# Layer norm, then causal attention gated by a SiLU feed-forward, with residual

A Trainium2 kernel in Tile, and a series of changes to it. Each change is traced through the code, then its result is given.

The kernel normalizes each batch, keeps its transpose in `xnT`, and splits the fp32 operands of its projections and attention products into a float32r high part and a low remainder whose three products sum in PSUM. A loop over 64 steps, ordered by group, batch and head, computes scores on TensorE, adds the mask and takes the row extreme on VectorE, and exponentiates on ScalarE. The weights of one head are turned by `turn_p` through 32×32 transposes and a DRAM round trip, split by `split_p` and multiplied with the values by `attend_last` one step later. Output projections of two-head groups accumulate in the DRAM tiles `acc_d`, and a second part computes the feed-forward gate, choosing a shorter product when the weights have no low bits. Tile derives the semaphores and the slots from the reads and writes of each tile.

## The reference

~~~python
import numpy as np
import jax
import jax.numpy as jnp
def _softmax(x, axis=-1):
    return jax.nn.softmax(x, axis=axis)
def _gelu(x):
    return jax.nn.gelu(x, approximate=True)
def _silu(x):
    return jax.nn.silu(x)
def _sigmoid(x):
    return jax.nn.sigmoid(x)
def _layernorm(x, axis=-1, eps=1e-05):
    m = jnp.mean(x, axis=axis, keepdims=True)
    v = jnp.var(x, axis=axis, keepdims=True)
    return (x - m) / jnp.sqrt(v + eps)
def _scatter_add(tgt, idx, src, axis=0):
    return tgt.at[idx].add(src)
def _segment_sum(src, seg, n):
    return jax.ops.segment_sum(src, seg, n)
kernel_name = 'mk_recurrent_d1_jaxref_r4_cca3bb'
def setup_inputs(seed: int=0):
    np.random.seed(seed)
    _w = jnp.asarray
    def _L0_attn_setup():
        import jax, jax.numpy as jnp
        import numpy as np
        BATCH, SEQ, D_MODEL, N_HEADS, D_HEAD = (2, 512, 512, 16, 128)
        ATTN_SCALE = np.sqrt(D_HEAD).astype(np.float32)
        IGNORE = jnp.float32(-100000.0)
        key = jax.random.key(seed)
        ks = jax.random.split(key, 5)
        init = 1.0 / np.sqrt(D_MODEL)
        return {'x': jax.random.normal(ks[0], (BATCH, SEQ, D_MODEL), jnp.float32), 'W_Q': jax.random.normal(ks[1], (N_HEADS, D_MODEL, D_HEAD), jnp.float32) * init, 'W_K': jax.random.normal(ks[2], (N_HEADS, D_MODEL, D_HEAD), jnp.float32) * init, 'W_V': jax.random.normal(ks[3], (N_HEADS, D_MODEL, D_HEAD), jnp.float32) * init, 'W_O': jax.random.normal(ks[4], (N_HEADS, D_HEAD, D_MODEL), jnp.float32) * init, 'b_Q': jnp.zeros((N_HEADS, D_HEAD), jnp.float32), 'b_K': jnp.zeros((N_HEADS, D_HEAD), jnp.float32), 'b_V': jnp.zeros((N_HEADS, D_HEAD), jnp.float32), 'b_O': jnp.zeros((D_MODEL,), jnp.float32)}
    _L0_attn_in = _L0_attn_setup()
    def _L0_ffn_setup():
        import jax, jax.numpy as jnp
        import numpy as np
        HIDDEN = 512
        INTER = 1408
        B, S = (2, 512)
        def _ternary(key, shape):
            return jax.random.randint(key, shape, -1, 2).astype(jnp.float32)
        key = jax.random.key(seed)
        ks = jax.random.split(key, 7)
        x = jax.random.normal(ks[0], (B, S, HIDDEN), dtype=jnp.float32)
        gate_w = _ternary(ks[1], (INTER, HIDDEN))
        up_w = _ternary(ks[2], (INTER, HIDDEN))
        down_w = _ternary(ks[3], (HIDDEN, INTER))
        gate_s = jax.random.uniform(ks[4], (INTER,), minval=0.01, maxval=0.1, dtype=jnp.float32)
        up_s = jax.random.uniform(ks[5], (INTER,), minval=0.01, maxval=0.1, dtype=jnp.float32)
        down_s = jax.random.uniform(ks[6], (HIDDEN,), minval=0.01, maxval=0.1, dtype=jnp.float32)
        return {'x': x, 'gate_w': gate_w, 'up_w': up_w, 'down_w': down_w, 'gate_s': gate_s, 'up_s': up_s, 'down_s': down_s}
    _L0_ffn_in = _L0_ffn_setup()
    _d = {'L0_attn_x': _L0_attn_in['x'], 'L0_attn_W_Q': _L0_attn_in['W_Q'], 'L0_attn_W_K': _L0_attn_in['W_K'], 'L0_attn_W_V': _L0_attn_in['W_V'], 'L0_attn_W_O': _L0_attn_in['W_O'], 'L0_attn_b_Q': _L0_attn_in['b_Q'], 'L0_attn_b_K': _L0_attn_in['b_K'], 'L0_attn_b_V': _L0_attn_in['b_V'], 'L0_attn_b_O': _L0_attn_in['b_O'], 'L0_ffn_gate_w': _L0_ffn_in['gate_w'], 'L0_ffn_up_w': _L0_ffn_in['up_w'], 'L0_ffn_down_w': _L0_ffn_in['down_w'], 'L0_ffn_gate_s': _L0_ffn_in['gate_s'], 'L0_ffn_up_s': _L0_ffn_in['up_s'], 'L0_ffn_down_s': _L0_ffn_in['down_s']}
    _x0 = _d['L0_attn_x']
    _d['L0_attn_x'] = jax.random.normal(jax.random.fold_in(jax.random.key(seed), 1), (4, 512, 512), dtype=_x0.dtype)
    del _x0
    return _d
def reference(L0_attn_x, L0_attn_W_Q, L0_attn_W_K, L0_attn_W_V, L0_attn_W_O, L0_attn_b_Q, L0_attn_b_K, L0_attn_b_V, L0_attn_b_O, L0_ffn_gate_w, L0_ffn_up_w, L0_ffn_down_w, L0_ffn_gate_s, L0_ffn_up_s, L0_ffn_down_s):
    def _L0_attn_ref(x, W_Q, W_K, W_V, W_O, b_Q, b_K, b_V, b_O):
        import jax, jax.numpy as jnp
        import numpy as np
        BATCH, SEQ, D_MODEL, N_HEADS, D_HEAD = (2, 512, 512, 16, 128)
        ATTN_SCALE = np.sqrt(D_HEAD).astype(np.float32)
        IGNORE = jnp.float32(-100000.0)
        q = jnp.einsum('bpd,hde->bphe', x, W_Q) + b_Q
        k = jnp.einsum('bpd,hde->bphe', x, W_K) + b_K
        v = jnp.einsum('bpd,hde->bphe', x, W_V) + b_V
        scores = jnp.einsum('bqhe,bkhe->bhqk', q, k) / ATTN_SCALE
        S = x.shape[1]
        causal = jnp.tril(jnp.ones((S, S), bool))
        scores = jnp.where(causal, scores, IGNORE)
        attn = jax.nn.softmax(scores, axis=-1)
        z = jnp.einsum('bkhe,bhqk->bqhe', v, attn)
        out = jnp.einsum('bqhe,hed->bqd', z, W_O) + b_O
        return out
    def _L0_ffn_ref(x, gate_w, up_w, down_w, gate_s, up_s, down_s):
        import jax, jax.numpy as jnp
        import numpy as np
        HIDDEN = 512
        INTER = 1408
        B, S = (2, 512)
        def _ternary(key, shape):
            return jax.random.randint(key, shape, -1, 2).astype(jnp.float32)
        b, s, h = x.shape
        xf = x.reshape(b * s, h)
        g = jnp.einsum('th,ih->ti', xf, gate_w) * gate_s
        u = jnp.einsum('th,ih->ti', xf, up_w) * up_s
        hdn = jax.nn.silu(g) * u
        out = jnp.einsum('ti,hi->th', hdn, down_w) * down_s
        return out.reshape(b, s, -1)
    x = L0_attn_x
    xn = _layernorm(x, axis=-1)
    s = _L0_attn_ref(xn, L0_attn_W_Q, L0_attn_W_K, L0_attn_W_V, L0_attn_W_O, L0_attn_b_Q, L0_attn_b_K, L0_attn_b_V, L0_attn_b_O)
    g = _silu(_L0_ffn_ref(xn, L0_ffn_gate_w, L0_ffn_up_w, L0_ffn_down_w, L0_ffn_gate_s, L0_ffn_up_s, L0_ffn_down_s))
    x = x + s * g
    return x
_drawn_inputs = setup_inputs
def setup_inputs(seed=0):
    import zlib
    import numpy as np
    out = dict(_drawn_inputs(seed))
    spreads = {'L0_attn_b_Q': (0.0, 0.315),
     'L0_attn_b_K': (0.0, 0.8),
     'L0_attn_b_V': (0.0, 0.1),
     'L0_attn_b_O': (0.0, 0.1)}
    factors = {}
    for name, (base, spread) in spreads.items():
        noise = np.random.default_rng([zlib.crc32(name.encode()), seed]).standard_normal(out[name].shape)
        drawn = base * np.exp(spread * noise) if base else spread * noise
        out[name] = jnp.asarray(drawn.astype(out[name].dtype))
    for name, factor in factors.items():
        out[name] = (out[name] * factor).astype(out[name].dtype)
    return out
~~~

## The kernel

This version passes the check below.

~~~python
import math
from contextlib import ExitStack
import concourse.bass as bass
import concourse.tile as tile
from concourse import mybir
from concourse.bass import ts
from concourse.masks import make_causal_mask, make_identity
from concourse._compat import with_exitstack
F32 = mybir.dt.float32
F32R = mybir.dt.float32r
I32 = mybir.dt.int32
AF = mybir.ActivationFunctionType
ALU = mybir.AluOpType
AX = mybir.AxisListType
PSUM = bass.MemoryType.PSUM
P = 128
HG = 2
IGNORE = -100000.0
EPS = 1e-5
BIG = 3.0e38
WARM = 24
LOW_BITS = (1 << 12) - 1
class Split:
    def __init__(self, hi, lo):
        self.hi, self.lo = hi, lo
    def __getitem__(self, at):
        return Split(self.hi[at], self.lo[at])
    @property
    def hi32(self):
        return self.hi.bitcast(F32)
@with_exitstack
def kernel_body(
    ctx: ExitStack,
    tc: tile.TileContext,
    x: bass.AP,
    w_q: bass.AP,
    w_k: bass.AP,
    w_v: bass.AP,
    w_o: bass.AP,
    consts: bass.AP,
    b_o: bass.AP,
    gate_w: bass.AP,
    up_w: bass.AP,
    down_w: bass.AP,
    down_s: bass.AP,
    out: bass.AP,
):
    nc = tc.nc
    B, S, D = x.shape
    H, E = w_o.shape[0], w_o.shape[1]
    NF = gate_w.shape[0]
    ND = D // P
    NT = S // P
    NG = H // HG
    SCALE = 1.0 / math.sqrt(E)
    const = ctx.enter_context(tc.tile_pool(name="const", bufs=1))
    keep = ctx.enter_context(tc.tile_pool(name="keep", bufs=1))
    dram = ctx.enter_context(tc.tile_pool(name="dram", bufs=1, space=bass.MemoryType.DRAM))
    xnT = [
        Split(
            keep.tile([P, ND, S], F32R, name=f"xh{b}", tag=f"xh{b}"),
            keep.tile([P, ND, S], F32R, name=f"xl{b}", tag=f"xl{b}"),
        )
        for b in range(B)
    ]
    acc_d = [
        [dram.tile([P, D], F32, name=f"acc{b}_{t}", tag=f"acc{b}_{t}") for t in range(NT)]
        for b in range(B)
    ]
    def mm3(ps, a, b, first, last):
        nc.tensor.matmul(ps, a.hi, b.lo, start=first, stop=False)
        nc.tensor.matmul(ps, a.hi, b.hi, start=False, stop=False)
        nc.tensor.matmul(ps, a.lo, b.hi, start=False, stop=last)
    with ExitStack() as at:
        lnp = at.enter_context(tc.tile_pool(name="lnp", bufs=NT))
        small = at.enter_context(tc.tile_pool(name="small", bufs=8))
        rawp = at.enter_context(tc.tile_pool(name="rawp", bufs=4))
        wqkp = at.enter_context(tc.tile_pool(name="wqkp", bufs=2))
        wvop = at.enter_context(tc.tile_pool(name="wvop", bufs=1))
        qkp = at.enter_context(tc.tile_pool(name="qkp", bufs=1))
        vp = at.enter_context(tc.tile_pool(name="vp", bufs=2 * NT))
        pp = at.enter_context(tc.tile_pool(name="pp", bufs=1))
        zp = at.enter_context(tc.tile_pool(name="zp", bufs=HG + 1))
        ap = at.enter_context(tc.tile_pool(name="ap", bufs=4))
        ps_st = at.enter_context(tc.tile_pool(name="ps_st", bufs=3, space=PSUM))
        ps_mm = at.enter_context(tc.tile_pool(name="ps_mm", bufs=5, space=PSUM))
        x_in = {}
        def load_x(b, t):
            xt = lnp.tile([P, D], F32, name="xt", tag="xt")
            nc.sync.dma_start(out=xt, in_=x[b, ts(t, P), :])
            x_in[b, t] = xt
        ident = const.tile([P, P], F32, name="ident")
        mask = const.tile([P, S], F32, name="mask")
        eps = const.tile([P, 1], F32, name="eps")
        def load_const(src, shape, name):
            t = const.tile(shape, F32, name=name)
            nc.gpsimd.dma_start(out=t, in_=src)
            return t
        load_on = [nc.sync]
        def stage(src, name):
            r = rawp.tile([P, D], F32, name=name, tag="raw")
            load_on[0].dma_start(out=r, in_=src)
            return r
        def split_w(dst, raw):
            nc.scalar.copy(dst.hi, raw)
            nc.gpsimd.tensor_tensor(dst.lo, raw, dst.hi32, ALU.subtract)
        def flat(s):
            return Split(s.hi.rearrange("p c e -> p (c e)"), s.lo.rearrange("p c e -> p (c e)"))
        def weight(pool, shape, name, tag):
            return Split(
                pool.tile(shape, F32R, name=name + "h", tag=tag + "h"),
                pool.tile(shape, F32R, name=name + "l", tag=tag + "l"),
            )
        wq, wk, wv, wo = {}, {}, {}, {}
        pending = []
        def split_pending(n):
            for due, dst, raw in [p for p in pending if p[0] <= n]:
                split_w(dst, raw)
            pending[:] = [p for p in pending if p[0] > n]
        def prepare(due, dst, src, name):
            pending.append((due, dst, stage(src, name)))
        def prepare_qk(h, due, due_k=None):
            for d, src, n, when in ((wq, w_q, "wq", due), (wk, w_k, "wk", due_k or due)):
                d[h] = weight(wqkp, [P, ND, E], f"{n}{h}", n)
                prepare(when, flat(d[h]), src[h].rearrange("p c e -> p (c e)"), f"{n}r{h}")
        def prepare_v(g, due):
            wv[g] = weight(wvop, [P, ND, HG * E], f"wv{g}", "wv")
            half = ND // 2
            for i in range(2):
                c = slice(i * half, (i + 1) * half)
                src = w_v[g][:, c, :].rearrange("p c e -> p (c e)")
                prepare(due, flat(wv[g][:, c, :]), src, f"wvr{g}_{i}")
        def prepare_o(g, due):
            wo[g] = weight(wvop, [P, HG, D], f"wo{g}", "wo")
            for i in range(HG):
                prepare(due, wo[g][:, i, :], w_o[g * HG + i], f"wor{g}_{i}")
        xn_of, lo_of = {}, {}
        mv_of, ln_of = {}, {}
        def ln_stats(b, tt):
            mv = small.tile([P, len(tt), 2], F32, name="mv")
            for k, t in enumerate(tt):
                st = small.tile([P, 6], F32, name="st")
                nc.vector.bn_stats(out=st, in_=x_in[b, t])
                nc.vector.bn_aggr(out=mv[:, k, :], in_=st)
            mv_of[b, tuple(tt)] = mv
        def ln_sd(b, tt):
            mv = mv_of.pop((b, tuple(tt)))
            sd = small.tile([P, len(tt)], F32, name="sd")
            nc.scalar.activation(sd, mv[:, :, 1], AF.Sqrt, bias=eps)
            for k, t in enumerate(tt):
                ln_of[b, t] = mv[:, k, :], sd[:, k : k + 1]
        def table(func):
            nc.scalar.activation(small.tile([P, 1], F32, name="junk"), eps, func)
        def warm_up():
            junk = ps_st.tile([P, NT, P], F32, name="warm", tag="st")
            for k in range(WARM):
                nc.tensor.transpose(junk[:, k % NT, :], ident, ident)
        def ln_normalize(b, t):
            xt = x_in.pop((b, t))
            mv, sd = ln_of.pop((b, t))
            rstd = small.tile([P, 1], F32, name="rstd")
            nc.vector.reciprocal(rstd, sd)
            xn = lnp.tile([P, D], F32, name="xn")
            nc.vector.tensor_scalar(xn, xt, mv[:, 0:1], rstd, ALU.subtract, ALU.mult)
            xn_of[b, t] = xn
        def ln_transpose(b, t):
            xn = xn_of.pop((b, t))
            pool, tag = ((ps_st, "st"), (ps_mm, "mm"))[t % 2]
            tr = pool.tile([P, ND, P], F32, name="tr", tag=tag)
            for c in range(ND):
                nc.tensor.transpose(tr[:, c, :], xn[:, ts(c, P)], ident)
            to = xnT[b][:, :, ts(t, P)]
            nc.scalar.copy(to.hi, tr)
            lo_of[b, t] = lambda: nc.vector.tensor_tensor(to.lo, tr, to.hi32, ALU.subtract)
        def ln_low(b, t):
            lo_of.pop((b, t))()
        v_of = {}
        def project_v(g, b, t):
            ps = ps_mm.tile([P, HG * E], F32, name="psv", tag="mm")
            for c in range(ND):
                mm3(ps, xnT[b][:, c, ts(t, P)], wv[g][:, c, :], c == 0, c == ND - 1)
            v = weight(vp, [P, HG * E], f"v{g}_{b}_{t}", "v")
            nc.scalar.copy(v.hi, ps)
            nc.vector.tensor_tensor(v.lo, ps, v.hi32, ALU.subtract)
            v_of.setdefault((g, b), []).append(v)
        def project(b, h, w, bias, name, parts=1):
            ps = ps_mm.tile([P, S], F32, name="ps" + name, tag="mm")
            q = weight(qkp, [P, S], name, name)
            for k in range(parts):
                at_ = ts(k, S // parts)
                for c in range(ND):
                    mm3(ps[:, at_], w[:, c, :], xnT[b][:, c, at_], c == 0, c == ND - 1)
                yield
                nc.scalar.activation(
                    q.hi[:, at_], ps[:, at_], AF.Identity, bias=bias[:, h : h + 1]
                )
                nc.vector.scalar_tensor_tensor(
                    q.lo[:, at_], ps[:, at_], bias[:, h : h + 1], q.hi32[:, at_],
                    ALU.add, ALU.subtract,
                )
            yield q
        PACK = ((3,), (2, 0), (1,))
        Q = 32
        NQ = P // Q
        NS = NT * (NT + 1) // 2
        row = [t * (t + 1) // 2 * P for t in range(NT)]
        slot = [j * NT - j * (j - 1) // 2 for j in range(NT)]
        def softmax(qT, kT):
            p = pp.tile([P, NS * P], F32, name="p", tag="p")
            of = [p[:, row[t] : row[t] + (t + 1) * P] for t in range(NT)]
            nmax = {}
            for pack in PACK:
                sc = ps_st.tile([P, S], F32, name="sc", tag="st")
                at_ = 0
                where = {}
                for t in pack:
                    n = (t + 1) * P
                    where[t] = sc[:, at_ : at_ + n]
                    mm3(where[t], qT[:, ts(t, P)], kT[:, :n], True, True)
                    at_ += n
                for t in pack:
                    n = (t + 1) * P
                    nmax[t] = small.tile([P, 1], F32, name="nmax", bufs=8)
                    nc.vector.tensor_tensor_reduce(
                        out=of[t],
                        in0=where[t],
                        in1=mask[:, S - n :],
                        scale=-SCALE,
                        scalar=BIG,
                        op0=ALU.add,
                        op1=ALU.min,
                        accum_out=nmax[t],
                    )
            for pack in PACK:
                for t in pack:
                    tot = small.tile([P, 1], F32, name="tot", bufs=8)
                    rtot = small.tile([P, 1], F32, name="rtot", bufs=8)
                    nc.scalar.activation(
                        of[t], of[t], AF.Exp, bias=nmax[t], scale=-1.0, accum_out=tot
                    )
                    nc.vector.reciprocal(rtot, tot)
                    nc.gpsimd.tensor_scalar(of[t], of[t], rtot, 1.0, ALU.mult, ALU.mult)
            return of
        def turn_p(of):
            sq = pp.tile([P, NQ, NS, Q], F32, name="sq", tag="sq")
            for pack in PACK:
                for t in pack:
                    for j in range(0, t + 1, 2):
                        n = min(2, t + 1 - j)
                        s0 = slot[j] + t - j
                        step = slot[j + 1] + t - j - 1 - s0 if n > 1 else 1
                        src = of[t][:, j * P : (j + n) * P]
                        dst = sq[:, :, s0 : s0 + (n - 1) * step + 1 : step, :]
                        nc.vector.transpose(
                            dst.rearrange("p a s i -> p s a i"),
                            src.rearrange("p (s a i) -> p s a i", s=n, i=Q),
                        )
            by_query = dram.tile([NQ, Q, NQ, NS * Q], F32, name="turn", tag="turn", bufs=2)
            nc.sync.dma_start(
                out=by_query.rearrange("b j a s -> (b j) (a s)"),
                in_=sq.rearrange("p a s i -> p (a s i)"),
            )
            raw = pp.tile([P, NQ, NS * Q], F32, name="ptr", tag="ptr", bufs=2)
            for a in range(NQ):
                nc.sync.dma_start(
                    out=raw[ts(a, Q)], in_=by_query[:, :, a, :].rearrange("b j s -> j b s")
                )
            return raw
        def split_p(raw):
            pt = weight(pp, [P, NS, P], "pt", "pt")
            half = NQ // 2
            for k in range(0, NQ, half):
                src = raw[:, k : k + half].rearrange("p b (s i) -> p b s i", i=Q)
                def dst(part):
                    return part[:, :, k * Q : (k + half) * Q].rearrange(
                        "p s (b i) -> p b s i", i=Q
                    )
                nc.scalar.copy(dst(pt.hi), src)
                nc.vector.tensor_tensor(dst(pt.lo), src, dst(pt.hi32), ALU.subtract)
            return pt
        def transpose_p(of):
            pt = weight(pp, [P, NS, P], "pt", "pt")
            pairs = [(j, t) for j in range(NT) for t in range(j, NT)]
            for s0 in range(0, NS, NT):
                n = min(NT, NS - s0)
                tr = ps_st.tile([P, n, P], F32, name="trp", tag="st")
                for k in range(n):
                    j, t = pairs[s0 + k]
                    nc.tensor.transpose(tr[:, k, :], of[t][:, ts(j, P)], ident)
                to = pt[:, s0 : s0 + n, :]
                nc.scalar.copy(to.hi, tr)
                nc.vector.tensor_tensor(to.lo, tr, to.hi32, ALU.subtract)
            return pt
        def attend(h, pt, vs):
            z = ps_mm.tile([P, NT, P], F32, name="z", tag="mm")
            for j in range(NT):
                c = slice(slot[j], slot[j] + NT - j)
                mm3(z[:, j:, :], vs[j][:, ts(h % HG, E)], pt[:, c, :], j == 0, j == NT - 1)
            zT = weight(zp, [P, NT, P], f"z{h}", "z")
            bias = bv_sb[:, h : h + 1]
            nc.scalar.activation(zT.hi, z, AF.Identity, bias=bias)
            nc.vector.scalar_tensor_tensor(zT.lo, z, bias, zT.hi32, ALU.add, ALU.subtract)
            return zT
        acc_in = {}
        def load_acc(g, b, t, a=None):
            if g > 0:
                if a is None:
                    a = ap.tile([P, D], F32, name="a", tag="a")
                nc.scalar.dma_start(out=a, in_=acc_d[b][t])
                acc_in[b, t] = a
        def project_out(g, b, t, zTs):
            ps = ps_mm.tile([P, D], F32, name="pso", tag="mm")
            for i in range(HG):
                mm3(ps, zTs[i][:, t, :], wo[g][:, i, :], i == 0, i == HG - 1)
            if g == 0:
                a = ap.tile([P, D], F32, name="a", tag="a")
                nc.vector.tensor_tensor(a, ps, bo_bc, ALU.add)
            else:
                a = acc_in.pop((b, t))
                nc.vector.tensor_tensor(a, ps, a, ALU.add)
            nc.sync.dma_start(out=acc_d[b][t], in_=a)
        def small_const():
            t = const.tile([P, 3 * H + 2 * NF], F32, name="consts")
            nc.scalar.dma_start(out=t, in_=consts)
            parts, at_ = [], 0
            for n in (H, H, H, NF, NF):
                parts.append(t[:, at_ : at_ + n])
                at_ += n
            return parts
        n_ffn = 3 * NF
        bits = const.tile([P, D], I32, name="bits")
        looks, looking = list(range(n_ffn)), []
        def load_look():
            if looks:
                k = looks.pop(0)
                src = (gate_w, up_w, down_w)[k % 3][k // 3]
                if k % 3 < 2:
                    src = src.rearrange("p c i -> p (c i)")
                raw = lnp.tile([P, D], F32, name=f"look{k}", tag="xt")
                nc.scalar.dma_start(out=raw, in_=src)
                looking.append(raw)
        def look():
            if looking:
                raw = looking.pop(0)
                nc.vector.tensor_tensor(bits, bits, raw.bitcast(I32), ALU.bitwise_or)
        def low_bits():
            nc.vector.tensor_single_scalar(bits, bits, LOW_BITS, ALU.bitwise_and)
            low = const.tile([P, 1], F32, name="low")
            nc.vector.tensor_reduce(low, bits, AX.X, ALU.max)
            return low
        def any_of(low):
            tot = ps_mm.tile([1, 1], F32, name="lows", tag="mm")
            nc.tensor.matmul(tot, low, ones, start=True, stop=True)
            got = const.tile([1, 1], I32, name="inexact")
            nc.vector.tensor_copy(got, tot)
            return got
        with tc.manual_schedule():
            nc.gpsimd.memset(eps, EPS)
            for t in range(NT):
                load_x(0, t)
            prepare_qk(0, -4, -3)
            prepare_v(0, -2)
            bq_sb, bk_sb, bv_sb, gs_sb, us_sb = small_const()
            table(AF.Sqrt)
            make_identity(nc, ident)
            warm_up()
            nc.gpsimd.memset(bits, 0)
            ones = const.tile([P, 1], F32, name="ones")
            nc.gpsimd.memset(ones, 1.0)
            nc.gpsimd.memset(mask, 0.0)
            make_causal_mask(nc, mask[:, S - P :], mask_val=IGNORE / SCALE)
            ln_stats(0, [0])
            ln_sd(0, [0])
            ln_stats(0, [1])
            ln_sd(0, [1])
            ln_normalize(0, 0)
            split_pending(-4)
            ln_transpose(0, 0)
            ln_stats(0, [2])
            ln_sd(0, [2])
            ln_normalize(0, 1)
            ln_low(0, 0)
            split_pending(-3)
            ln_transpose(0, 1)
            ln_low(0, 1)
            q_of = project(0, 0, wq[0], bq_sb, "q", 2)
            k_of = project(0, 0, wk[0], bk_sb, "k", 2)
            next(q_of)
            split_pending(-2)
            prepare_qk(1, -1)
            ln_stats(0, [3])
            ln_sd(0, [3])
            ln_normalize(0, 2)
            ln_transpose(0, 2)
            ln_normalize(0, 3)
            ln_low(0, 2)
            ln_transpose(0, 3)
            next(k_of)
            ln_low(0, 3)
            next(q_of)
            next(k_of)
            split_pending(-1)
            table(AF.Exp)
            qT = next(q_of)
            kT = next(k_of)
            for t in range(NT):
                load_x(1, t)
            bo_bc = load_const(b_o.broadcast_to([P, D]), [P, D], "bo_bc")
            ds_bc = load_const(down_s.broadcast_to([P, D]), [P, D], "ds_bc")
            project_v(0, 0, 0)
            load_on[0] = nc.scalar
            heads = [(g, b, i) for g in range(NG) for b in range(B) for i in range(HG)]
            zs = {}
            inexact, before, raw = None, None, None
            def attend_last(before, pt):
                g, b, i = before
                zs.setdefault((g, b), []).append(attend(g * HG + i, pt, v_of[g, b]))
            for n, (g, b, i) in enumerate(heads):
                h = g * HG + i
                nxt = heads[n + 1] if n + 1 < len(heads) else None
                gb = g * B + b
                prev = divmod(gb - 1, B) if gb > 0 else None
                ln_next = g == 0 and i == 0 and b + 1 < B
                ln_b = None
                if g == 0 and (b, i) == (0, 0):
                    ln_b = 1
                if g == 0 and i == HG - 1 and b + 2 < B:
                    ln_b = b + 2
                def fill(ks):
                    for t in ks:
                        if i == 0 and not (n == 0 and t == 0):
                            project_v(g, b, t)
                        if i == HG - 1 and prev is not None:
                            project_out(*prev, t, zs[prev])
                if n == 1:
                    pt = split_p(raw)
                of = softmax(qT, kT)
                if n > 1:
                    pt = split_p(raw)
                split_pending(n)
                look()
                half = NT // 2 if nxt is not None else NT - 1
                fill(range(0, half))
                if prev is not None:
                    cut = NT // 2 if n + HG < len(heads) else NT - 1
                    for t in range(cut) if i == 0 else range(cut, NT):
                        load_acc(*prev, t)
                if nxt is None:
                    for k, tag in enumerate(("wvh", "wvl")):
                        two = wvop.tile([P, 2, D], F32, name=f"a_last{k}", tag=tag)
                        for t in range(2):
                            load_acc(g, b, 2 * k + t, two[:, t, :])
                per_g = B * HG
                if (b, i) == (0, HG - 1):
                    prepare_o(g, n + 1)
                if g + 1 < NG:
                    if (b, i) == (1, HG - 1):
                        prepare_qk((g + 1) * HG, (g + 1) * per_g - 2)
                    if (b, i) == (2, HG - 1):
                        prepare_v(g + 1, (g + 1) * per_g - 1)
                    if (b, i) == (B - 1, 0):
                        prepare_qk((g + 1) * HG + 1, (g + 1) * per_g - 1)
                if g > 0:
                    load_look()
                if nxt is not None:
                    raw_next = turn_p(of)
                    if ln_b is not None and n != 1:
                        ln_stats(ln_b, range(NT))
                    nh = nxt[0] * HG + nxt[2]
                    *_, qT = project(nxt[1], nh, wq[nh], bq_sb, "q")
                    if n == 0:
                        ln_sd(ln_b, range(NT))
                        table(AF.Exp)
                    if ln_next:
                        for t in range(NT):
                            ln_normalize(b + 1, t)
                if before is not None and n > 2:
                    attend_last(before, pt)
                if nxt is not None:
                    *_, kT = project(nxt[1], nh, wk[nh], bk_sb, "k")
                    raw = raw_next
                if n in (1, 2):
                    attend_last(before, pt)
                if n == 1:
                    ln_stats(ln_b, range(NT))
                if ln_b is not None and n > 0:
                    ln_sd(ln_b, range(NT))
                    table(AF.Exp)
                if ln_next:
                    fill(range(half, NT))
                    for t in range(NT):
                        ln_transpose(b + 1, t)
                        ln_low(b + 1, t)
                    if b + 2 < B:
                        for t in range(NT):
                            load_x(b + 2, t)
                if nxt is None:
                    pt = transpose_p(of)
                if not ln_next:
                    fill(range(half, NT))
                before = g, b, i
                if n == len(heads) - 4:
                    assert not looks and not looking
                    low = low_bits()
                if n == len(heads) - 3:
                    inexact = any_of(low)
            last = (NG - 1, B - 1)
            zs[last].append(attend(H - 1, pt, v_of[last]))
            for t in range(NT):
                project_out(*last, t, zs[last])
    def ffn(exact):
        with ExitStack() as ff:
            fraw = None if exact else ff.enter_context(tc.tile_pool(name="fraw", bufs=2))
            fw = ff.enter_context(tc.tile_pool(name="fw", bufs=6 if exact else 2))
            wdp = ff.enter_context(tc.tile_pool(name="wdp", bufs=1))
            hp = ff.enter_context(tc.tile_pool(name="hp", bufs=NF + 1))
            fp = ff.enter_context(tc.tile_pool(name="fp", bufs=2))
            fa = ff.enter_context(tc.tile_pool(name="fa", bufs=NT if exact else 2))
            ps_g = ff.enter_context(tc.tile_pool(name="ps_g", bufs=2, space=PSUM))
            ps_d = ff.enter_context(tc.tile_pool(name="ps_d", bufs=2, space=PSUM))
            def fsplit(pool, shape, name, tag):
                return Split(
                    pool.tile(shape, F32R, name=name + "h", tag=tag + "h"),
                    pool.tile(shape, F32R, name=name + "l", tag=tag + "l"),
                )
            def fweight(pool, src, name, tag):
                hi = pool.tile([P, D], F32R, name=name + "h", tag=tag + "h")
                if exact:
                    nc.gpsimd.dma_start(out=hi, in_=src)
                    return Split(hi, None)
                lo = pool.tile([P, D], F32R, name=name + "l", tag=tag + "l")
                raw = fraw.tile([P, D], F32, name="r" + name, tag="fraw")
                nc.sync.dma_start(out=raw, in_=src)
                nc.scalar.copy(hi, raw)
                nc.vector.tensor_tensor(lo, raw, hi.bitcast(F32), ALU.subtract)
                return Split(hi, lo)
            def mm(ps, acts, w, weights_stay, first, last):
                pairs = [(acts.lo, w.hi), (acts.hi, w.hi)]
                if not exact:
                    pairs.append((acts.hi, w.lo))
                for k, (a, b) in enumerate(pairs):
                    l, r = (b, a) if weights_stay else (a, b)
                    nc.tensor.matmul(
                        ps, l, r, start=first and k == 0, stop=last and k == len(pairs) - 1
                    )
            wd, hid = {}, {}
            def gate_up(b, f):
                ps = {}
                ws = {}
                for n, src in (("g", gate_w), ("u", up_w)):
                    ws[n] = fweight(fw, src[f].rearrange("p c i -> p (c i)"), f"w{n}{f}", "w" + n)
                if b == 0 and f >= NF // 2:
                    for k in range(2 * (f - NF // 2), min(NF, 2 * (f - NF // 2 + 1))):
                        wd[k] = fweight(wdp, down_w[k], f"wd{k}", f"wd{k}")
                for n in "gu":
                    ps[n] = ps_g.tile([P, S], F32, name="p" + n, tag="p" + n)
                    w = Split(ws[n].hi.rearrange("p (c i) -> p c i", i=P),
                              None if exact else ws[n].lo.rearrange("p (c i) -> p c i", i=P))
                    for c in range(ND):
                        mm(ps[n], xnT[b][:, c, :],
                           Split(w.hi[:, c, :], None if exact else w.lo[:, c, :]),
                           True, c == 0, c == ND - 1)
                sg = fp.tile([P, S], F32, name="sg")
                nc.scalar.activation(sg, ps["g"], AF.Silu, scale=gs_sb[:, f : f + 1])
                hd = fp.tile([P, S], F32, name="hd")
                nc.vector.scalar_tensor_tensor(
                    hd, ps["u"], us_sb[:, f : f + 1], sg, ALU.mult, ALU.mult
                )
                s = fsplit(hp, [P, S], f"h{f}", "h")
                nc.scalar.copy(s.hi, hd)
                nc.vector.tensor_tensor(s.lo, hd, s.hi32, ALU.subtract)
                hid.setdefault(b, []).append(s)
            tail_in = {}
            def load_tail(b, tt):
                for t in tt:
                    a = fa.tile([P, D], F32, name="fa")
                    nc.sync.dma_start(out=a, in_=acc_d[b][t])
                    xt = fa.tile([P, D], F32, name="fx")
                    nc.sync.dma_start(out=xt, in_=x[b, ts(t, P), :])
                    tail_in[b, t] = a, xt
            def down(b, t, parts=1):
                if not exact:
                    load_tail(b, [t])
                a, xt = tail_in.pop((b, t))
                o = fp.tile([P, D], F32, name="o")
                for k in range(parts):
                    c = ts(k, D // parts)
                    pd = ps_d.tile([P, D // parts], F32, name="pd")
                    for f in range(NF):
                        w = Split(wd[f].hi[:, c], None if exact else wd[f].lo[:, c])
                        mm(pd, hid[b][f][:, ts(t, P)], w, False, f == 0, f == NF - 1)
                    nc.vector.tensor_tensor(o[:, c], pd, ds_bc[:, c], ALU.mult)
                    nc.scalar.activation(o[:, c], o[:, c], AF.Silu)
                    nc.vector.tensor_tensor(o[:, c], o[:, c], a[:, c], ALU.mult)
                    nc.vector.tensor_tensor(o[:, c], o[:, c], xt[:, c], ALU.add)
                    nc.sync.dma_start(out=out[b, ts(t, P), c], in_=o[:, c])
            with tc.manual_schedule():
                for b in range(B):
                    for f in range(NF):
                        gate_up(b, f)
                        if f == 0 and b > 0:
                            for t in range(NT):
                                down(b - 1, t)
                    if exact:
                        load_tail(b, range(NT))
                for t in range(NT):
                    down(B - 1, t, 2 if t == NT - 1 else 1)
    flag = nc.values_load(inexact, min_val=0, max_val=P * LOW_BITS)
    with tc.If(flag == 0) as cond:
        ffn(True)
    with cond.Else():
        ffn(False)
def kernel(**inputs):
    import numpy as np
    import concourse.bacc as bacc
    from concourse.bass_utils import run_bass_kernel_spmd
    a = {k: np.asarray(v) for k, v in inputs.items()}
    x = a["L0_attn_x"]
    H, D, E = a["L0_attn_W_Q"].shape
    F = a["L0_ffn_gate_w"].shape[0]
    ND, NF = D // P, F // P
    def by_head(w):
        return w.reshape(H, ND, P, E).transpose(0, 2, 1, 3)
    def by_chunk(w):
        return w.reshape(NF, P, ND, P).transpose(0, 3, 2, 1)
    laid = {
        "x": x,
        "w_q": by_head(a["L0_attn_W_Q"]),
        "w_k": by_head(a["L0_attn_W_K"]),
        "w_v": a["L0_attn_W_V"]
        .reshape(H // HG, HG, ND, P, E)
        .transpose(0, 3, 2, 1, 4)
        .reshape(H // HG, P, ND, HG * E),
        "w_o": a["L0_attn_W_O"],
        "consts": np.concatenate(
            [
                a["L0_attn_b_Q"].T,
                a["L0_attn_b_K"].T,
                a["L0_attn_b_V"].T,
                a["L0_ffn_gate_s"].reshape(NF, P).T,
                a["L0_ffn_up_s"].reshape(NF, P).T,
            ],
            axis=1,
        ),
        "b_o": a["L0_attn_b_O"].reshape(1, D),
        "gate_w": by_chunk(a["L0_ffn_gate_w"]),
        "up_w": by_chunk(a["L0_ffn_up_w"]),
        "down_w": a["L0_ffn_down_w"].T.reshape(NF, P, D),
        "down_s": a["L0_ffn_down_s"].reshape(1, D),
    }
    nc = bacc.Bacc("TRN2", target_bir_lowering=False, num_devices=1)
    arrays, args = {}, []
    for name, v in laid.items():
        v = np.ascontiguousarray(v)
        arrays[f"in_{name}"] = v
        args.append(
            nc.dram_tensor(f"in_{name}", v.shape, mybir.dt.from_np(v.dtype), kind="ExternalInput").ap()
        )
    args.append(nc.dram_tensor("out_0", x.shape, F32, kind="ExternalOutput").ap())
    with tile.TileContext(nc) as tc:
        kernel_body(tc, *args)
    r = run_bass_kernel_spmd(nc, [arrays], core_ids=[0])
    return r.results[0]["out_0"]
~~~

## The check

Each version is built for the chip and then run in the instruction-level simulator with its race detector on. The run must end, and the outputs must be finite and agree with the reference within bounds. A version can fail by a data race (a PSUM bank conflict among them), a semaphore race, a deadlock, NaN or inf, wrong values, a read of memory that it has not written, or a refusal by the build. The simulator fills memory that was never written with NaN and refuses most reads of bytes that still belong to an earlier tile. Tile gives a tile its slot at its first write; tiles of one tag take their slots in the order in which the code first writes them, while other ready work may be reordered; a deadlock over slots is found when the kernel is built.

## Change 1, to the kernel above

~~~diff
--- before.py
+++ after.py
@@ -185,7 +185,9 @@
             v_of.setdefault((g, b), []).append(v)
         def project(b, h, w, bias, name, parts=1):
             ps = ps_mm.tile([P, S], F32, name="ps" + name, tag="mm")
-            q = weight(qkp, [P, S], name, name)
+            both = qkp.tile([P, 2, S], F32R, name=name, tag=name)
+            q = Split(both[:, 0, :], both[:, 1, :])
+            q.both = both
             for k in range(parts):
                 at_ = ts(k, S // parts)
                 for c in range(ND):
@@ -199,7 +201,7 @@
                     ALU.add, ALU.subtract,
                 )
             yield q
-        PACK = ((3,), (2, 0), (1,))
+        PACK = ((3,), (2,), (1, 0))
         Q = 32
         NQ = P // Q
         NS = NT * (NT + 1) // 2
@@ -216,15 +218,24 @@
                 for t in pack:
                     n = (t + 1) * P
                     where[t] = sc[:, at_ : at_ + n]
-                    mm3(where[t], qT[:, ts(t, P)], kT[:, :n], True, True)
+                    if t > 0:
+                        mm3(where[t], qT[:, ts(t, P)], kT[:, :n], True, True)
                     at_ += n
+                if 0 in pack:
+                    two = sc[:, at_ - P : at_ + P]
+                    nc.tensor.matmul(two, qT.hi[:, :P], kT.both[:, :, :P], start=True, stop=False)
+                    nc.tensor.matmul(where[0], qT.lo[:, :P], kT.hi[:, :P], start=False, stop=True)
                 for t in pack:
                     n = (t + 1) * P
+                    add = mask[:, S - n :]
+                    if t == 0:
+                        add = small.tile([P, P], F32, name="add", bufs=1)
+                        nc.vector.tensor_tensor(add, two[:, P:], mask[:, S - P :], ALU.add)
                     nmax[t] = small.tile([P, 1], F32, name="nmax", bufs=8)
                     nc.vector.tensor_tensor_reduce(
                         out=of[t],
                         in0=where[t],
-                        in1=mask[:, S - n :],
+                        in1=add,
                         scale=-SCALE,
                         scalar=BIG,
                         op0=ALU.add,
~~~

The high and low parts of each q and k projection now share one tile, `PACK` is regrouped, and block 0's scores come from a double-width matmul over `kT.both` plus a second matmul. Two things are to be checked: whether `start=True` on `two` leaves block 1's finished sums in `sc` intact while `where[0]` still accumulates, and whether `add` supplies the high-by-low product and the causal mask exactly once.

`sc` is one bank of 512 fp32 columns. In the pack `(1, 0)` block 1 takes columns 0:256 and block 0 takes 256:384, so `at_` ends at 384 and `two` is 256:512. Block 1's three matmuls are issued before the one with `start=True` on `two`. The Trainium skill ("PSUM — Partial Sum Buffer") states that such a matmul clears the written bits of the bank but not its data. Nothing accumulates into 0:256 afterwards, so block 1's sums stay. The same matmul sets the bits of 256:512, so the `start=False` matmul adds onto `where[0]`.

`kT.both[:, :, :P]` streams 128 high columns, then 128 low ones: high by high lands in 256:384, high by low in 384:512. `add` is `two[:, P:]` plus `mask[:, S - P :]`, and for `t == 0` the reduce reads `where[0]` and `add`, with no separate mask. Three products and one mask enter once each. Each of the two VectorE instructions has a single PSUM input. `softmax` reads the joint q and k tiles before the next `project` claims their slots.

Verdict: it passes the check.

Result: the version passed the check.

## Change 2, on top of change 1

~~~diff
--- before.py
+++ after.py
@@ -446,8 +446,6 @@
                 if n == 1:
                     pt = split_p(raw)
                 of = softmax(qT, kT)
-                if n > 1:
-                    pt = split_p(raw)
                 split_pending(n)
                 look()
                 half = NT // 2 if nxt is not None else NT - 1
@@ -485,12 +483,10 @@
                     if ln_next:
                         for t in range(NT):
                             ln_normalize(b + 1, t)
-                if before is not None and n > 2:
-                    attend_last(before, pt)
                 if nxt is not None:
                     *_, kT = project(nxt[1], nh, wk[nh], bk_sb, "k")
                     raw = raw_next
-                if n in (1, 2):
+                if before is not None:
                     attend_last(before, pt)
                 if n == 1:
                     ln_stats(ln_b, range(NT))
~~~

The `split_p(raw)` call after `softmax` is taken out, and one `attend_last` after the projection of `kT` serves every head that has a predecessor. Two things are to be checked: whether `zs[prev]` holds both heads' results before `project_out` reads them, and whether the `pt` passed to `attend_last` holds the weights of the head in `before` at every `n`.

A group's step with `i` equal to 1 appends the result of its head 0 to `zs`, and the following step, with `i` equal to 0, appends head 1. `project_out(*prev, t, zs[prev])` runs only where `i == HG - 1`, one step later still, so two entries are there. `zp` has `HG + 1` = 3 slots: two for `zs[prev]` and one for the running group. For the last group, step 63 appends one entry and the closing `attend` the other. The first place holds.

The only `split_p(raw)` left stands under `if n == 1:`, where `raw` is head 0 of batch 0. The name `pt` is next assigned by `pt = transpose_p(of)` at step 63, after that step's `attend_last`. `turn_p` still fills `raw_next`, but no line reads it after step 1. Steps 2 to 63 thus multiply the values of 62 different heads by the weights of step 0. The tile keeps its slot and its contents are finite, so nothing is refused; the attention sums are wrong in all four batches.

Verdict: it gives wrong values.

Result: the version gave wrong values.

~~~text
output 0 (4, 512, 512): relative error 3.194e-01 (under 2e-2 is asked for); farthest at (2, 17, 356): 7.873016357421875 for -9.283185958862305
~~~

## Change 3, on top of change 1

~~~diff
--- before.py
+++ after.py
@@ -443,12 +443,12 @@
                             project_v(g, b, t)
                         if i == HG - 1 and prev is not None:
                             project_out(*prev, t, zs[prev])
+                early = n < HG * HG or nxt is None
                 if n == 1:
                     pt = split_p(raw)
                 of = softmax(qT, kT)
-                if n > 1:
+                if n > 1 and early:
                     pt = split_p(raw)
-                split_pending(n)
                 look()
                 half = NT // 2 if nxt is not None else NT - 1
                 fill(range(0, half))
@@ -475,6 +475,10 @@
                     load_look()
                 if nxt is not None:
                     raw_next = turn_p(of)
+                if not early:
+                    pt = split_p(raw)
+                split_pending(n)
+                if nxt is not None:
                     if ln_b is not None and n != 1:
                         ln_stats(ln_b, range(NT))
                     nh = nxt[0] * HG + nxt[2]
@@ -485,12 +489,10 @@
                     if ln_next:
                         for t in range(NT):
                             ln_normalize(b + 1, t)
-                if before is not None and n > 2:
-                    attend_last(before, pt)
                 if nxt is not None:
                     *_, kT = project(nxt[1], nh, wk[nh], bk_sb, "k")
                     raw = raw_next
-                if n in (1, 2):
+                if before is not None:
                     attend_last(before, pt)
                 if n == 1:
                     ln_stats(ln_b, range(NT))
~~~

From the fifth head to the last but one, `split_p(raw)` runs after `turn_p(of)`; `split_pending(n)` moves below the `prepare` calls, and `attend_last` follows the projection of `kT`. Two things are to be checked: whether the four `raw` slots suffice for everything staged before `split_pending(n)` runs, and whether `pt` holds the weights of `before` on both sides of `early`.

`rawp` has 4 slots of tag `raw`. Step 3 stages `wqr2` and `wkr2`, due 6; step 5 stages `wvr1_0` and `wvr1_1`, due 7. Nothing falls due at steps 4 and 5, so all four are held. Step 6 has `(b, i) == (B - 1, 0)` and calls `prepare_qk` for head 3, whose `stage` starts a DMA into a fifth tile, `wqr3`.

A slot comes free only once `split_w` has read `wqr2` or `wkr2`, and `split_pending(6)` now stands below that call. `load_on[0]` is `nc.scalar`, so the DMA is issued from the scalar engine; `nc.scalar.copy(dst.hi, raw)` follows on that engine, in code order under `tc.manual_schedule()`. The Trainium skill ("DMA: Bandwidth & Descriptors") says that the issuing sequencer holds a DMA's wait. The DMA waits for the copy, and the copy stands behind the DMA.

For `pt`, `raw` is rebound only after the projection of `kT`, so `split_p` reads head `n - 1` both at steps 2, 3 and 63 and at steps 4 to 62. That place holds, but step 6 cannot be scheduled.

Verdict: it deadlocks.

Result: the version deadlocked.

~~~text
DeadlockException: Deadlock detected!
Tile wqr3_1604 (needed by I-1605, InstDMACopy from kernel.py::102) is waiting for a slot of tag 'raw' of pool 'rawp' (bufs=4); all of that tag's slots are held by wkr2_1035, wqr2_1031, wvr1_0_1430, wvr1_1_1432.
If the tiles on a line above must be live at the same time, raise bufs= for their tag or give some of them another tag.
  line 673, in kernel: with tile.TileContext(nc) as tc:
~~~

## Change 4, on top of change 1

~~~diff
--- before.py
+++ after.py
@@ -443,15 +443,20 @@
                             project_v(g, b, t)
                         if i == HG - 1 and prev is not None:
                             project_out(*prev, t, zs[prev])
+                early = n < HG * HG or nxt is None
                 if n == 1:
                     pt = split_p(raw)
                 of = softmax(qT, kT)
-                if n > 1:
+                if n > 1 and early:
                     pt = split_p(raw)
-                split_pending(n)
                 look()
                 half = NT // 2 if nxt is not None else NT - 1
                 fill(range(0, half))
+                if nxt is not None:
+                    raw_next = turn_p(of)
+                if not early:
+                    pt = split_p(raw)
+                split_pending(n)
                 if prev is not None:
                     cut = NT // 2 if n + HG < len(heads) else NT - 1
                     for t in range(cut) if i == 0 else range(cut, NT):
@@ -474,7 +479,6 @@
                 if g > 0:
                     load_look()
                 if nxt is not None:
-                    raw_next = turn_p(of)
                     if ln_b is not None and n != 1:
                         ln_stats(ln_b, range(NT))
                     nh = nxt[0] * HG + nxt[2]
@@ -485,12 +489,10 @@
                     if ln_next:
                         for t in range(NT):
                             ln_normalize(b + 1, t)
-                if before is not None and n > 2:
-                    attend_last(before, pt)
                 if nxt is not None:
                     *_, kT = project(nxt[1], nh, wk[nh], bk_sb, "k")
                     raw = raw_next
-                if n in (1, 2):
+                if before is not None:
                     attend_last(before, pt)
                 if n == 1:
                     ln_stats(ln_b, range(NT))
~~~

`turn_p(of)` and `split_pending(n)` now come right after the first `fill`, `split_p(raw)` follows `turn_p` unless `early`, and `attend_last` follows the projection of `kT`. Two things are to be checked: whether `raw` keeps the previous head's weights while `turn_p` fills the other `ptr` slot, and whether `split_pending(n)` frees enough `raw` slots before the `prepare` calls stage more.

`ptr` has `bufs=2`. At step `n` the name `raw` is head `n - 1`, and `turn_p(of)` fills `raw_next` for head `n`, in the slot of head `n - 2`, whose `split_p` was written at step `n - 1`. `raw = raw_next` comes only after the projection of `kT`. So `split_p(raw)` reads head `n - 1` at step 1 before `softmax`, at steps 2, 3 and 63 after it, and at steps 4 to 62 after `turn_p`. Every `attend_last` follows that split and precedes the next one, so the single `pt` slot holds the head in `before`.

`raw` of `rawp` has 4 slots. Within group 0, step 1 stages two tiles that step 2 splits; step 3 stages two, due 6; step 5 stages two, due 7. At step 6 `split_pending(n)` stands above the `prepare` calls and reads out the two due tiles, and `prepare_qk` stages two more: four held. Step 7 splits all four, before step 8 projects with the new `wv`. Later groups shift these steps by 8, so the peak is never above four.

Verdict: it passes the check.

Result: the version passed the check.

## Change 5, on top of change 4

~~~diff
--- before.py
+++ after.py
@@ -447,8 +447,7 @@
                 if n == 1:
                     pt = split_p(raw)
                 of = softmax(qT, kT)
-                if n > 1 and early:
-                    pt = split_p(raw)
+                split_pending(n)
                 look()
                 half = NT // 2 if nxt is not None else NT - 1
                 fill(range(0, half))
~~~

The `split_p(raw)` call guarded by `n > 1 and early` is replaced by a `split_pending(n)` call, while the later `split_pending(n)` stays. Two things are to be checked: whether `pt` holds the weights of `before` at every `attend_last`, including heads where `early` is true, and whether splitting before `fill` leaves `wv` and `wo` intact for the projections that still read them.

`early` is true for `n` from 0 to 3 and for `n = 63`. After the diff, `split_p(raw)` has two calls: one under `if n == 1:`, and one under `if not early:`, which covers steps 4 to 62. At steps 2, 3 and 63 nothing assigns `pt` before `attend_last(before, pt)`. Steps 2 and 3 therefore reuse the weights of head 0, batch 0, split at step 1, for head 1 of batch 0 and head 0 of batch 1. Step 63 reuses the tile split at step 62, which is head 15 of batch 2, for head 14 of batch 3; `transpose_p(of)` comes after that call. Three of the 64 results are wrong, and they reach batches 0, 1 and 3.

The other place holds. A new `wv` is due at a step with `i` equal to 1, where `fill` projects no values; a new `wo` is due where `i` is 0, and there `fill` calls no `project_out`. The second `split_pending(n)` finds nothing due, since the first removed those entries and no `prepare` stands between. The weights are right, but `pt` belongs to the wrong head.

Verdict: it gives wrong values.

Result: the version gave wrong values.

~~~text
output 0 (4, 512, 512): relative error 7.056e-02 (under 2e-2 is asked for); farthest at (1, 21, 411): 0.08688461780548096 for 4.032751083374023
~~~
